# A change to a kernel

A Trainium2 kernel in raw Bass for eight cores. Each change is traced through the code before it is run; then its result is given, and at the end why.

## The inputs

The reference program's inputs, by name, type and shape, before any split over the cores:

~~~text
L0_attn_hidden_states: float32 [8, 2048, 1024]
L0_attn_Wq: float32 [256, 1024]
L0_attn_Wk: float32 [256, 1024]
L0_attn_Wv: float32 [1024, 1024]
L0_attn_Wo: float32 [1024, 1024]
L0_attn_g_weight: float32 [64]
L0_ffn_W1: float32 [4096, 1024]
L0_ffn_b1: float32 [4096]
L0_ffn_W2: float32 [1024, 4096]
L0_ffn_b2: float32 [1024]
~~~

## The kernel

This version passes the check below. Parts that the changes do not touch are left out, as marked.

~~~python
import contextlib
import math
import numpy as np
import concourse.bass as bass
import concourse.mybir as mybir
from concourse.bass_utils import run_bass_kernel_spmd
F32 = mybir.dt.float32
BF16 = mybir.dt.bfloat16
AF = mybir.ActivationFunctionType
ALU = mybir.AluOpType
AX = mybir.AxisListType.X
T = 2048
D = 1024
E = 64
FF = 4096
NT = 16
KD = 8
NI = 32
NJ = 32
SC = 1.0 / math.sqrt(32.0)
BI = 4.0 / math.sqrt(32.0)
# ... lines 22 to 30 stand in the diff
    return ("v", n) if n % 16 == 15 else ("vk", n)
def side_unit(i):
    B, ph = i // 4, i % 4
    if i < 16:
        base = 16 + 4 * (B - 1)
        if ph == 2:
            return ("qk", B + 1)
        if ph == 3:
            return ("qv" if B else "qg", B + 1)
        if B:
            return (("vv", base), ("v1", base + 2))[ph]
    elif B < 7 and ph in (1, 2):
        return (("qk", "qg")[ph - 1], B + 1)
    return None
def side_value(B):
    return 16 + 4 * (B - 2) + 3
def value_unit(n):
    if not 16 <= n < 28:
        return own_unit(n)
    m, r = divmod(n - 16, 4)
    return (("vv", n), ("vv", n - 1), ("v1", n), ("qv", m + 2))[r]
def square_unit(B):
    return ("qv" if 2 <= B <= 4 else "qg", B)
N_FIRST = 18
N_SETUP = 27
def unit_table():
    order = [("q", 0), ("k", 0), ("qg", 0)]
    for i in range(NI):
# ... lines 59 to 75 stand in the diff
D_DONE = []
for _kind, _n in UNITS:
# ... lines 78 to 109 stand in the diff
    wqk_d = nc.dram_tensor("wqk", [2, 128, KD, 256], F32, kind="ExternalInput").ap()
    wv_d = nc.dram_tensor("wv", [2, KD, 128, 512], F32, kind="ExternalInput").ap()
    wo_d = nc.dram_tensor("wo", [KD, 2, 128, 512], F32, kind="ExternalInput").ap()
    g_d = nc.dram_tensor("g128", [128, 1], F32, kind="ExternalInput").ap()
    w1_d = nc.dram_tensor("w1r", [16, 4, 128, 512], F32, kind="ExternalInput").ap()
    b1_d = nc.dram_tensor("b1r", [128, 32], F32, kind="ExternalInput").ap()
    w2_d = nc.dram_tensor("w2r", [16, 4, 128, 512], F32, kind="ExternalInput").ap()
    b2_d = nc.dram_tensor("b2r", [1, D], F32, kind="ExternalInput").ap()
    out_d = nc.dram_tensor("out", [T, D], F32, kind="ExternalOutput").ap()
    res_scr = nc.dram_tensor("res_scr", [T, D], F32, kind="Internal").ap()
    def at(name, shape, dt, off_kb):
        return nc.alloc_sbuf_tensor_at(name, shape, dt,
                                       offset=SBUF_BASE + int(off_kb * KB))
    xnT = at("xnT", [128, NT, KD, 128], BF16, 0)
    stg = at("stg", [128, 2, 2048], F32, 32)
    consts = at("consts", [128, 384], F32, 204)
    b2bc = at("b2bc", [128, D], BF16, 205.5)
    w1t = at("w1t", [128, 6, KD, 128], BF16, 48)
    hT = at("hT", [128, NJ, T], BF16, 76)
    w2t = ([at(f"w2t{u}", [128, 4, 512], BF16, 60 + 4 * u) for u in range(4)]
           + [at("w2t4", [128, 4, 512], BF16, 52),
              at("w2t5", [128, 4, 512], BF16, 56),
              at("w2t6", [128, 4, 512], BF16, 48)]
# ... lines 133 to 138 stand in the diff
    rst = at("rst", [128, 2, D], F32, 68)
    wqk = at("wqk_sb", [128, 2, KD, 256], BF16, 76)
    wv = at("wv_sb", [128, 2, KD, 512], BF16, 84)
    xr = at("xr", [128, 4, D], F32, 60)
    xn_tm = at("xn_tm", [128, 2, D], BF16, 200)
    ident = at("ident", [128, 128], BF16, 48)
    hio = at("hio", [128, 8], F32, 48.25)
    htmp = at("htmp", [128, 8], F32, 48.5)
    hmask = at("hmask", [128, 8], F32, 48.75)
    wo = at("wo_sb", [128, KD, D], BF16, 100)
    yT = at("yT", [128, NT, KD, 128], BF16, 116)
    qblk = at("qblk", [128, 2, 8, 512], BF16, 148)
    qkT = at("qkT", [128, 2, 2, 512], BF16, 164)
    vk = at("vk", [128, 2, 1024], BF16, 168)
    v2 = at("v2", [128, 12, 512], BF16, 48)
    kf0 = at("kf0", [128, 2, 8, 8, 16], BF16, 172)
    kf1 = at("kf1", [128, 2, 2, 128], BF16, 176)
# ... lines 156 to 174 left out
    C_S1, C_S2, C_TH, C_T1, C_T1N, C_T2, C_T2N = 5, 6, 7, 8, 9, 10, 11
    C_A1, C_A2 = 16, 32
# ... lines 177 to 184 left out
    C_ONES = 256
    def cc(col, n=1):
        return consts[:, col:col + n]
    nc.const_aps.register(F32, 0.0, cc(C_Z))
    nc.const_aps.register(F32, 1.0, cc(C_O))
    pSS = nc.alloc_psum_tensor("pSS", [128, 1024], F32)
    pST = nc.alloc_psum_tensor("pST", [128, 1024], F32)
    pY = nc.alloc_psum_tensor("pY", [128, 1024], F32)
# ... lines 193 to 205 stand in the diff
    class Ring:
        def __init__(self, name, k):
            self.s = [S(f"{name}{n}") for n in range(k)]
        def inc(self, dma, i):
# ... lines 210 to 217 stand in the diff
    sIO = S("sIO"); sMS = S("sMS"); sSU = S("sSU")
    sLB = S("sLB"); sLA = S("sLA"); sLS = S("sLS"); sLR = S("sLR"); sXN = S("sXN")
    pWU = S("pWU"); pYD = S("pYD"); pU = S("pU"); pH = S("pH")
    pTH = S("pTH"); pO = S("pO"); pT = S("pT")
    aT = S("aT"); aW = S("aW"); aYS = S("aYS"); aRS = S("aRS"); aS0 = S("aS0")
    sA1 = S("sA1"); sA1D = S("sA1D"); sA2 = S("sA2"); aG = S("aG")
    dQM = S("dQM"); dMK = S("dMK"); dW = S("dW"); dKF = S("dKF"); dRD = S("dRD"); dRC = S("dRC")
    dNM = S("dNM"); dS1 = S("dS1"); sTR = S("sTR"); sTH = S("sTH"); sTC = S("sTC")
    sWOG = S("sWOG"); sT1 = S("sT1"); sT2 = S("sT2"); sTA = S("sTA")
    dRB = S("dRB"); dRX = S("dRX"); dOE = S("dOE")
# ... lines 228 to 230 left out
    def unit_filled(e, key):
        e.wait_ge(pWU, UID[key] + 1)
    def unit_emptied(e, key):
        if EMPTIED_BY[key[0]] == "A":
            e.wait_ge(aW, A_DONE[UID[key]])
        else:
            e.wait_ge(dW, D_DONE[UID[key]])
    def bank_free(e, key):
        m = LAST_ON_PAIR[UID[key]]
        if m is not None:
            unit_emptied(e, UNITS[m])
    def q_ready(e, B):
        unit_emptied(e, ("qk" if B else "q", B))
    def k_ready(e, B):
        unit_emptied(e, ("qk" if B else "k", B))
    TURN = (pW, pSS, pST, pY)
    def turned(e, t):
# ... lines 248 to 260 stand in the diff
        q_ready(e, B)
        for h in heads:
            e.dma_start(out=qblk[16 * h:16 * h + 16, B % 2, h, :],
                        in_=qkT[16 * h:16 * h + 16, B % 2, 0, :]).then_inc(done, 16)
    def sync_stream(e):
# ... lines 266 to 282 stand in the diff
            x_in(t)
        e.dma_start(out=cc(C_G), in_=g_d).then_inc(dC, 16)
        e.dma_start(out=consts[:, C_B1:C_B1 + 32], in_=b1_d).then_inc(dC, 16)
        def q_raw(B):
            q_ready(e, B)
            for g in range(2):
                e.dma_start(out=qf1[64:128, B % 2, g, :],
                            in_=qkT[64 * g:64 * g + 64, B % 2, 0, :]).then_inc(dQR, 16)
        def y_out(i):
            e.wait_ge(dNM, i + 1)
            if i >= 2:
                dYT.wait_done(e, i - 2)
            dYT.inc(e.dma_start(
                out=yT[:, i % 16, 4 * (i // 16):4 * (i // 16) + 4, :],
                in_=ytm[:, i % 2, :].rearrange("p (b i) -> p b i", b=4, i=128),
                transpose=True), i)
        def res_out(c):
# ... lines 300 to 322 stand in the diff
                e.wait_ge(dOE, n - 1)
            dRL.inc(e.dma_start(out=res[:, n % 2, :],
                                in_=res_scr[t * 128:(t + 1) * 128,
                                            dh * 512:(dh + 1) * 512]), n)
            if n >= 2:
                e.wait_ge(dRX, n - 1)
            dXS.inc(e.dma_start(out=xs[:, n % 2, :],
                                in_=x_d[t * 128:(t + 1) * 128,
                                        dh * 512:(dh + 1) * 512]), n)
        def final_out(n):
            t, dh = (n % 16), n // 16
            e.wait_ge(dOE, n + 1)
            dO.inc(e.dma_start(out=out_d[t * 128:(t + 1) * 128,
                                         dh * 512:(dh + 1) * 512],
                               in_=osb[:, n % 2, :]), n)
        e.wait_ge(sT2, 14)
# ... lines 339 to 349 left out
    def gp_stream(e):
# ... lines 351 to 362 left out
        e.memset(qf1[:].rearrange("p a g t -> p (a g t)"), 1.0).then_inc(sMS, 1)
        e.memset(qblk[:, 1, :, :].rearrange("p h t -> p (h t)").bitcast(F32),
                 0.0).then_inc(sMS, 1)
        for t in range(3):
            dX.wait_done(e, t)
        e.dma_start(out=wqk[:, 0, :, :], in_=wqk_d[0]).then_inc(dQK[0], 16)
        dX.wait_done(e, 3)
        for n in range(2):
# ... lines 371 to 383 stand in the diff
                q_block(e, Q_BEFORE[(kind, u)], range(4, 8), dQP)
            before = [m for m in range(n) if STG[m] == STG[n]]
            if before:
                was, wu = LOADS[before[-1]]
                if was == "a1" and wu < len(A1_DVE):
                    e.wait_ge(sA1D, wu + 1)
# ... lines 390 to 396 stand in the diff
    def vec_stream(e):
        su = [0]
        def pub(ins):
            su[0] += 1
            ins.then_inc(sSU, 1)
        def fence():
            e.wait_ge(sSU, su[0])
        def ln_a(t):
            dX.wait_done(e, t)
            s6 = C_ST + 12 * (t % 2)
            e.bn_stats(cc(s6, 6), xr[:, t % 4, 0:512]).then_inc(sLB, 1)
            e.bn_stats(cc(s6 + 6, 6), xr[:, t % 4, 512:1024]).then_inc(sLB, 1)
            e.wait_ge(sLB, 2 * t + 2)
            e.bn_aggr(cc(C_MV + 2 * (t % 2), 2), cc(s6, 12)).then_inc(sLA, 1)
        def ln_b(t):
# ... lines 412 to 418 stand in the diff
            e.tensor_scalar(xn_tm[:, t % 2, :], xr[:, t % 4, :],
                            cc(C_MV + 2 * (t % 2)), cc(C_RC + t % 2),
                            ALU.subtract, ALU.mult).then_inc(sXN, 1)
        pub(e.memset(cc(C_EPS), 1e-5))
        pub(e.memset(cc(C_BI), BI))
        pub(e.memset(cc(C_Z), 0.0))
        pub(e.memset(cc(C_O), 1.0))
        pub(e.memset(consts[:, C_ONES:C_ONES + 128], 1.0))
        e.wait_ge(sIO, 2)
        t2 = tio[:].rearrange("p a b -> p (a b)")
        pub(e.tensor_single_scalar(ident[:], t2, 0.0, ALU.is_equal))
# ... lines 430 to 433 left out
        pub(e.tensor_single_scalar(tril[:], t2, 0.0, ALU.is_ge))
# ... lines 435 to 437 left out
        pub(e.tensor_reduce(Bh[:], Ix[:, :, 0:16], AX, ALU.add))
        pub(e.tensor_copy(L0[:, :, 0, :], Ix[:, :, 0:16]))
        ixw = Ix[:, :, 1:17]
        window = bass.AP(ixw.tensor, ixw.offset,
                         [list(ixw.ap[0]), [25, 8], [1, 7], [1, 16]])
        pub(e.tensor_tensor(L0[:, :, 1:8, :],
                            Ix[:, :, 0:16].unsqueeze(2).broadcast_to([128, 8, 7, 16]),
                            window, ALU.add))
        pub(e.tensor_tensor(L1[:], Ix[:, :, 0:8], Ix[:, :, 8:16], ALU.add))
# ... lines 447 to 452 left out
        assert su[0] == N_FIRST
        ln_a(0)
        ln_a(1)
        ln_b(0)
        ln_a(2)
        ln_b(1)
        ln_a(3)
        ln_b(2)
        ln_b(3)
# ... lines 462 to 480 left out
        pub(e.tensor_scalar(tril05[:], t2, 0.0, 0.5, ALU.is_ge, ALU.mult))
        assert su[0] == N_SETUP
        def empty_first(kind, half):
            unit_filled(e, (kind, 0))
            e.tensor_copy(qkT[:, 0, half, :], bank((kind, 0))).then_inc(dW, 1)
        def empty_qk(B):
            unit_filled(e, ("qk", B))
            e.tensor_copy(qkT[:, B % 2, :, :].rearrange("p a t -> p (a t)"),
                          banks(("qk", B))).then_inc(dW, 1)
        def features_k(i):
            b = i % 2
            unit_emptied(e, own_unit(i))
            kx = vk[:, b, 512:1024].rearrange("p (h f) -> p h f", h=8, f=64)
            k16 = kx[:, :, 0:16]
            p0 = list(k16.ap[0])
            e.tensor_tensor(kf0[:, b, :, 0, :], k16, kx[:, :, 48:64], ALU.mult)
# ... lines 497 to 507 left out
            q1 = list(o1.ap[0])
# ... lines 509 to 517 left out
        def rms_and_scale(i):
            b = i % 2
            e.wait_ge(aRS, i + 1)
            ri = cc(C_RI + 8 * b, 8)
            e.reciprocal(ri, cc(C_SR + 8 * b, 8)).then_inc(dRC, 1)
            if i >= 2:
                dYT.wait_done(e, i - 2)
            e.wait_ge(dRC, i + 1)
            e.tensor_tensor(
                ytm[:, b, :].rearrange("p (h f) -> p h f", h=8, f=E),
                pY[:, 512 * b:512 * b + 512].rearrange("p (h f) -> p h f", h=8, f=E),
                ri.unsqueeze(2).broadcast_to([128, 8, E]), ALU.mult).then_inc(dNM, 1)
        def empty_wo(i):
            c = i - 16
            unit_filled(e, ("wo", i))
            if c >= 2:
                dRS.wait_done(e, c - 2)
            e.tensor_copy(rst[:, c % 2, :], banks(("wo", i))).then_inc(dW, 1)
        def abs_sum(key, col):
# ... lines 537 to 542 stand in the diff
            e.wait_ge(sTH, n + 1)
            e.tensor_scalar(cc(col), cc(C_TH), 0.5, None, ALU.mult).then_inc(sTC, 1)
            e.tensor_scalar(cc(col + 1), cc(C_TH), -0.5, None,
                            ALU.mult).then_inc(sTC, 1)
            e.wait_ge(sTC, 2 * n + 2)
        tern = [0]
        def ternary(dst, key, col, done, part=slice(0, 2048)):
            load_done(e, key)
            src = stg[:, STG[LID[key]], part]
            dst = dst[:, part]
            e.tensor_single_scalar(dst, src, cc(col + 1), ALU.is_lt).then_inc(sTA, 1)
            tern[0] += 1
            e.wait_ge(sTA, tern[0])
            last = e.scalar_tensor_tensor(dst, src, cc(col), dst, ALU.is_gt,
# ... lines 557 to 559 left out
        def ternary1(u, part=slice(0, 2048)):
            if u >= 3:
                e.wait_ge(pH, 4 * (u - 2))
            s = (2 * u) % 6
            ternary(w1t[:, s:s + 2, :, :].rearrange("p s k f -> p (s k f)"),
                    ("t1", u), C_T1, sT1, part)
        def ternary2(u):
# ... lines 567 to 569 left out
            if u >= 4:
                e.wait_ge(pH, {4: 56, 5: 60}.get(u, 64))
            if u >= 14:
                e.wait_ge(pO, 16)
            ternary(w2t[u][:].rearrange("p j f -> p (j f)"), ("t2", u), C_T2, sT2)
        empty_first("q", 0)
        q_ready(e, 0)
        for h in range(8):
# ... lines 578 to 583 stand in the diff
            b = i % 2
            unit_emptied(e, ("s", i))
            e.tensor_tensor(Am[:, b, :, :], Am[:, b, :, :],
# ... lines 587 to 592 stand in the diff
            if i >= 1:
                rms_and_scale(i - 1)
            if (i + 1) % 16 < 15 and i + 1 < NI:
                features_k(i + 1)
            for t in ln_tiles(i)[:1]:
                ln_b(t)
            if i % 16 < 15:
                e.wait_ge(pU, updates(i))
                e.tensor_tensor(
                    st1[:].rearrange("p g (j f) -> p g j f", j=4, f=E),
# ... lines 603 to 610 stand in the diff
                n = A1_DVE.index(i)
                abs_sum(("a1", n), C_A1 + n)
            e.wait_ge(aYS, i + 1)
            e.tensor_reduce(cc(C_SS + 8 * b, 8),
                            ysq[:].rearrange("p (h f) -> p h f", h=8, f=E),
                            AX, ALU.add).then_inc(dRD, 1)
            for t in ln_tiles(i)[1:]:
# ... lines 618 to 624 stand in the diff
                                    ALU.mult).then_inc(sWOG, 1)
            if i == TH_SLOT - 1:
                e.wait_ge(sA1, len(A1_ACT))
                e.wait_ge(sA1D, len(A1_DVE))
                e.tensor_reduce(cc(C_S1), cc(C_A1, 16), AX, ALU.add).then_inc(sTR, 1)
            if i == TH_SLOT:
                unit_filled(e, ("th", 0))
                e.tensor_copy(cc(C_S1), bank(("th", 0))[:, 0:1]).then_inc(dW, 1)
                unit_emptied(e, ("th", 0))
                threshold(cc(C_S1), 0, C_T1)
            if i in (28, 29):
                ternary1(0, slice(1024 * (i - 28), 1024 * (i - 27)))
# ... lines 637 to 650 stand in the diff
        ternary2(1)
        ternary1(14)
        ternary2(2)
        ternary1(15)
        for u in range(3, 14):
            ternary2(u)
        e.wait_ge(dB2, 16)
        for n in range(32):
# ... lines 659 to 663 left out
            e.tensor_tensor(res[:, n % 2, :], res[:, n % 2, :],
                            b2bc[:, dh * 512:dh * 512 + 512], ALU.add).then_inc(dRB, 1)
            dXS.wait_done(e, n)
            e.wait_ge(dRB, n + 1)
            e.tensor_tensor(res[:, n % 2, :], res[:, n % 2, :], xs[:, n % 2, :],
                            ALU.add).then_inc(dRX, 1)
# ... lines 670 to 673 left out
            e.tensor_tensor(osb[:, n % 2, :], out_bank(n), res[:, n % 2, :],
                            ALU.add).then_inc(dOE, 1)
    def sca_stream(e):
        e.wait_ge(sSU, 4)
        e.activation(cc(C_J), cc(C_Z), AF.Sqrt)
        def ln_sqrt(t):
            e.wait_ge(sLA, t + 1)
            e.activation(cc(C_SD + t % 2), cc(C_MV + 2 * (t % 2) + 1), AF.Sqrt,
                         bias=cc(C_EPS)).then_inc(sLS, 1)
        def empty_own(n):
            key = own_unit(n)
            unit_filled(e, key)
            if key[0] == "vk":
                ins = e.copy(vk[:, n % 2, :], banks(key))
            elif key[0] == "v":
                ins = e.copy(vk[:, n % 2, 0:512], bank(key))
# ... lines 690 to 695 stand in the diff
                         banks(("q2", n)), AF.Square).then_inc(aW, 1)
        def empty_side(key):
            kind, n = key
            unit_filled(e, key)
            if kind == "vv":
                ins = e.copy(v2[:, n - 16:n - 14, :].rearrange("p c f -> p (c f)"),
                             banks(key))
            elif kind == "v1":
                ins = e.copy(v2[:, n - 16, :], bank(key))
            else:
                e.activation(qf1[0:32, n % 2, 0, :], bank(key)[0:32, :], AF.Square)
                ins = e.activation(qf1[32:64, n % 2, 1, :], bank(key)[32:64, :],
                                   AF.Square)
                if kind == "qv":
                    ins = e.copy(values(side_value(n)), bank(key, 1))
            ins.then_inc(aW, 1)
        def rms_sqrt(i):
            e.wait_ge(dRD, i + 1)
            e.activation(cc(C_SR + 8 * (i % 2), 8), cc(C_SS + 8 * (i % 2), 8), AF.Sqrt,
                         scale=1.0 / E, bias=cc(C_EPS)).then_inc(aRS, 1)
        def abs_sum(key, col, done):
            load_done(e, key)
            buf = stg[:, STG[LID[key]], :]
            e.activation(buf, buf, AF.Abs, accum_out=cc(col)).then_inc(done, 1)
        def turn_out(t):
            e.wait_ge(pT, t + 1)
            e.copy(xnT[:, t, :, :].rearrange("p k f -> p (k f)"),
                   TURN[t][:]).then_inc(aT, 1)
        ln_sqrt(0)
        for t in range(1, 4):
            ln_sqrt(t)
            turn_out(t - 1)
        turn_out(3)
        e.wait_ge(sMS, 3)
        empty_side(("qg", 0))
        for i in range(NI):
            b = i % 2
            unit_filled(e, ("s", i))
            e.activation(Am[:, b, :, :].rearrange("p h f -> p (h f)"),
# ... lines 735 to 741 stand in the diff
                empty_own(i + 1)
            for t in ln_tiles(i)[:1]:
                ln_sqrt(t)
            if i % 16 < 15:
                e.wait_ge(pU, updates(i))
# ... lines 747 to 760 stand in the diff
        e.wait_ge(dC, 32)
        for j in range(NJ):
            for p in range(2):
                g = 2 * j + p
# ... lines 765 to 772 stand in the diff
            for kd in range(KD):
                mm = e.matmul(dst, wqk[:, hf, kd, o:o + 128],
                              xnT[:, t0:t0 + 4, kd, :],
                              start=(kd == 0), stop=(kd == KD - 1))
# ... lines 777 to 783 stand in the diff
                mm = e.matmul(dst, xnT[:, c, kd, :], wv[:, hf, kd, :],
                              start=(kd == 0), stop=(kd == KD - 1))
            return mm
        def own(n):
            key = own_unit(n)
            B, c4 = n // 4, n % 4
            bank_free(e, key)
            if key[0] != "kx":
                mm = proj_v(bank(key), n)
            if key[0] != "v":
                k_ready(e, B)
                mm = e.matmul(bank(key, 1 if key[0] == "vk" else 0),
# ... lines 796 to 798 left out
            mm.then_inc(pWU, 1)
        def spread_q(n):
            key = ("q2", n)
            B, c4 = n // 4, n % 4
            bank_free(e, key)
            q_ready(e, B)
            for h in range(8):
                mm = e.matmul(banks(key)[:, 128 * h:128 * h + 128],
                              L0[:, h, :, :].rearrange("p o i -> p (o i)"),
# ... lines 808 to 813 stand in the diff
                e.wait_ge(dQK[0], 16)
                for t in range(4):
                    turned(e, t)
            proj_q_or_k(bank(key), 0, o).then_inc(pWU, 1)
        def side(key):
            kind, n = key
            bank_free(e, key)
            if kind == "qk":
                if n == 4:
                    e.wait_ge(dQK[1], 16)
# ... lines 824 to 826 left out
                mm = proj_q_or_k(bank(key, 1), n, 128)
            elif kind == "vv":
                proj_v(bank(key, 0), n)
                mm = proj_v(bank(key, 1), n + 1)
            elif kind == "v1":
                mm = proj_v(bank(key), n)
            else:
                q_ready(e, n)
                mm = e.matmul(bank(key)[0:64, :], L1[:].rearrange("p h i -> p (h i)"),
                              qkT[:, n % 2, 0, :], start=True, stop=True)
                if kind == "qv":
                    mm = proj_v(bank(key, 1), side_value(n))
            mm.then_inc(pWU, 1)
        def scores(i):
            B, c4 = i // 4, i % 4
            key = ("s", i)
            bank_free(e, key)
            if c4 == 0:
                if B == 0:
                    e.wait_ge(dQM, 8)
                else:
                    e.wait_ge(dQS, 64 * B)
                    e.wait_ge(dQP, 64 * B)
                k_ready(e, B)
            for n in range(2):
                mm = e.matmul(bank(key, n),
# ... lines 853 to 856 left out
            mm.then_inc(pWU, 1)
        def y_before(i):
            b, B, c4 = i % 2, i // 4, i % 4
            yb = pY[:, 512 * b:512 * b + 512]
            if i >= 2:
                e.wait_ge(dNM, i - 1)
            unit_emptied(e, value_unit(i))
# ... lines 864 to 867 left out
            unit_emptied(e, ("q2", i))
            if c4 == 0 or i % 16 == 1:
                unit_emptied(e, square_unit(B))
# ... lines 871 to 882 left out
        def y_within(i):
            b = i % 2
            yb = pY[:, 512 * b:512 * b + 512]
            e.wait_ge(dMK, i + 1)
            for h in range(8):
                mm = e.matmul(yb[:, E * h:E * h + E], Am[:, b, h, :],
                              values(i)[:, E * h:E * h + E], start=False, stop=True,
                              skip_group_check=True)
            mm.then_inc(pYD, 1)
        def update(i):
# ... lines 893 to 895 left out
            for h in range(8):
                e.matmul(pST[:, E * h:E * h + E],
                         kf0[:, b, h, :, :].rearrange("p o i -> p (o i)"),
                         values(i)[:, E * h:E * h + E], start=(first and h == 0),
                         stop=True, skip_group_check=True)
            for g in range(2):
                mm = e.matmul(pST[:, 512 + 256 * g:768 + 256 * g], kf1[:, b, g, :],
                              values(i)[:, 256 * g:256 * g + 256],
                              start=(first and g == 0), stop=True,
                              skip_group_check=True)
            mm.then_inc(pU, 1)
# ... lines 907 to 913 stand in the diff
                for k in range(KD):
                    mm = e.matmul(bank(key, dh), yT[:, c, k, :],
                                  wo[:, k, 512 * dh:512 * dh + 512],
                                  start=(k == 0), stop=(k == KD - 1))
# ... lines 918 to 929 stand in the diff
        for i in range(NI):
            more = i + 1 < NI
            scores(i)
            if i == 0:
# ... lines 934 to 939 stand in the diff
            if i % 16 < 15:
# ... lines 941 to 948 stand in the diff
                bank_free(e, ("th", 0))
# ... lines 950 to 976 stand in the diff
                        mm = e.matmul(ps[:, 512 * half:512 * half + 512],
                                      w1t[:, j % 6, kd, :],
                                      xnT[:, 4 * tb:4 * tb + 4, kd, :],
# ... lines 980 to 985 stand in the diff
        for j in range(2, NJ):
            up(j)
        def down_free(n):
            if n < 8:
                e.wait_ge(aG, 61 + n // 2)
            else:
                e.wait_ge(dOE, n - 7)
        def down(n, j):
# ... lines 994 to 997 left out
        for dh in range(2):
            n0 = 16 * dh
            for j in range(NJ):
                if j % 4 == 0:
                    e.wait_ge(sT2, 8 * dh + j // 4 + 1)
                for n in range(n0, n0 + 8):
                    if j == 0:
                        down_free(n)
                    mm = down(n, j)
                    if j == NJ - 1:
                        mm.then_inc(pO, 1)
            for n in range(n0 + 8, n0 + 16):
                down_free(n)
                for j in range(NJ):
                    mm = down(n, j)
                mm.then_inc(pO, 1)
# ... lines 1014 to 1021 left out
def kernel(L0_attn_hidden_states, L0_attn_Wq, L0_attn_Wk, L0_attn_Wv,
# ... lines 1023 to 1029 left out
    wq = f32(L0_attn_Wq).T.reshape(KD, 128, 2, 128)
    wk = f32(L0_attn_Wk).T.reshape(KD, 128, 2, 128)
    wqk = packed(np.concatenate([wq, wk], axis=3).transpose(2, 1, 0, 3))
    wv = packed(f32(L0_attn_Wv).T.reshape(KD, 128, 2, 512).transpose(2, 0, 1, 3))
    wo = packed(f32(L0_attn_Wo).T.reshape(KD, 128, 2, 512).transpose(0, 2, 1, 3))
    g128 = packed(np.tile(f32(L0_attn_g_weight), 2).reshape(128, 1))
    w1r = packed(f32(L0_ffn_W1).T.reshape(KD, 128, 16, 2, 128)
# ... lines 1037 to 1044 left out
    shared = {"wqk": wqk, "wv": wv, "wo": wo, "g128": g128, "w1r": w1r,
              "b1r": b1r, "w2r": w2r, "b2r": b2r}
    in_maps = [dict(shared, x=packed(x[c])) for c in range(8)]
    res = run_bass_kernel_spmd(nc, in_maps, core_ids=list(range(8)))
# ... lines 1049 to 1051 left out
~~~

## The check

Each version is built for the chip and then run in the instruction-level simulator with its race detector on. The run must end, and the outputs must be finite and agree with the reference within bounds. A version can fail by a data race, a semaphore race, a deadlock, NaN or inf, wrong values, a read of memory that it has not written, or a refusal by the build. The simulator fills memory that was never written with NaN and refuses most reads of bytes that still belong to an earlier tile. The race detector takes semaphore waits and drains, with what follows from them, as order. Queue order serves between TensorE's matmuls and transposes, except in the row-tile case below; on another engine it does not order a compute instruction's write after an earlier compute instruction's read, whatever the distance. It also counts as data races, when nothing orders them, two engines on one PSUM bank and 32-partition quadrant, reads included; two matmuls from different row tiles of one tiling mode into one bank and quadrant; and two Pool instructions in which different Q7 cores both read or both write the same 16 partitions, the cores being counted from each operand's start partition. A wait on an engine's compute instruction covers its earlier compute instructions. Most reads of SBUF or PSUM bytes last written under another tensor's name are refused, padding included.

## Change 1, to the kernel above

~~~diff
--- before.py
+++ after.py
@@ -22,9 +22,20 @@
 KB = 1024
 SBUF_BASE = 16512
 EMPTIED_BY = {"q": "D", "k": "D", "qk": "D", "qg": "A", "qv": "A", "s": "A",
-              "vk": "A", "v": "A", "kx": "A", "q2": "A", "vv": "A", "v1": "A",
+              "vk": "A", "v": "A", "kx": "A", "q2": "A", "vv": "A", "v1": "A", "t": "A",
               "wo": "D", "th": "D"}
 TH_SLOT = 26
+TH2_J = 20
+def ln_tiles(i):
+    if i == 0:
+        return (5,)
+    if i == 1:
+        return (6, 7)
+    return (i + 6,) if i <= 9 else ()
+def turned_first(i):
+    return (i + 4,) if i in (1, 2) else (i + 5,) if 3 <= i <= 10 else ()
+def turned_late(i):
+    return {0: (4,), 2: (7,)}.get(i, ())
 def own_unit(n):
     if 16 <= n < 28:
         return ("kx", n)
@@ -59,17 +70,19 @@
         order += [("s", i)]
         if i == 0:
             order += [("vk", 0)]
+        order += [("t", t) for t in turned_first(i)]
         if i + 1 < NI:
             order += [own_unit(i + 1)]
             if (i + 1) % 16:
                 order += [("q2", i + 1)]
-        if i >= 18:
-            order += [("wo", i - 2)]
+        order += [("t", t) for t in turned_late(i)]
+        if i >= 19:
+            order += [("wo", i - 3)]
         if side_unit(i) is not None:
             order += [side_unit(i)]
         if i == TH_SLOT:
             order += [("th", 0)]
-    return order + [("wo", 30), ("wo", 31)]
+    return order + [("wo", 29), ("wo", 30), ("wo", 31)]
 UNITS = unit_table()
 UID = {u: n for n, u in enumerate(UNITS)}
 A_DONE = []
@@ -78,32 +91,30 @@
     A_DONE.append((A_DONE[-1] if A_DONE else 0) + (EMPTIED_BY[_kind] == "A"))
     D_DONE.append((D_DONE[-1] if D_DONE else 0) + (EMPTIED_BY[_kind] == "D"))
 PAIR_NO = [(n - UID[("s", 31)]) % 2 for n in range(len(UNITS))]
-PAIR_NO[UID[("wo", 30)]] = PAIR_NO[UID[("wo", 31)]] = 1
-assert PAIR_NO[UID[("wo", 29)]] == 1
+assert PAIR_NO[UID[("wo", 28)]] == 1
+PAIR_NO[UID[("wo", 29)]] = 1
+PAIR_NO[UID[("wo", 30)]] = 0
+PAIR_NO[UID[("wo", 31)]] = 2
 LAST_ON_PAIR = [max([m for m in range(n) if PAIR_NO[m] == PAIR_NO[n]], default=None)
                 for n in range(len(UNITS))]
-LOADS = [("a1", n) for n in range(16)] + [("t1", n) for n in range(3)]
-for _m in range(8):
-    LOADS += [("t1", 3 + _m), ("a2", 2 * _m), ("a2", 2 * _m + 1)]
-LOADS += [("t1", 11), ("t1", 12), ("t2", 0), ("t1", 13), ("t2", 1),
-          ("t1", 14), ("t2", 2), ("t1", 15)]
+LOADS = [("a1", n) for n in range(16)] + [("t1", n) for n in range(13)]
+LOADS += [("t2", 0), ("t1", 13), ("t2", 1), ("t1", 14), ("t2", 2), ("t1", 15)]
 LOADS += [("t2", n) for n in range(3, 16)]
 LID = {x: n for n, x in enumerate(LOADS)}
 STG = [n % 2 for n in range(len(LOADS))]
 STG[LID[("t2", 14)]] = 1
 STG[LID[("t2", 15)]] = 1
 ORD = [STG[:n + 1].count(STG[n]) for n in range(len(LOADS))]
-Q_BEFORE = {("a1", 2): 2, ("a1", 4): 3, ("a1", 8): 4, ("a1", 12): 5, ("t1", 0): 6,
-            ("t1", 2): 7}
+Q_BEFORE = {("a1", 2): 3, ("a1", 6): 4, ("a1", 9): 5, ("a1", 13): 6, ("t1", 1): 7}
 T_PE = 4
-A1_DVE = list(range(9, 16))
-A1_ACT = list(range(16, 25))
+A1_DVE = list(range(10, 16))
+A1_ACT = list(range(16, 26))
 def updates(i):
     return i + 1 if i < 15 else i
 def pair_of(g):
     if g < 4:
-        return ("SS", "ST")[g % 2]
-    return ("Y", "W", "SS", "ST")[g % 4]
+        return ("SS", "ST", "ST", "W")[g]
+    return ("SS", "ST", "W", "Y")[g % 4]
 def build_program():
     nc = bass.Bass("TRN2", target_bir_lowering=False)
     x_d = nc.dram_tensor("x", [T, D], F32, kind="ExternalInput").ap()
@@ -133,6 +144,7 @@
            + [at(f"w2t{7 + u}", [128, 4, 512], BF16, 4 * u) for u in range(7)]
            + [at("w2t14", [128, 4, 512], BF16, 64)]
            + [at("w2t15", [128, 4, 512], BF16, 60)])
+    stg2 = at("stg2", [128, 2, 2048], F32, 188)
     xs = at("xs", [128, 2, 512], F32, 28)
     res = at("res", [128, 2, 512], F32, 32)
     osb = at("osb", [128, 2, 512], F32, 36)
@@ -193,13 +205,13 @@
     pW = nc.alloc_psum_tensor("pW", [128, 1024], F32)
     PAIR = {"SS": pSS, "ST": pST, "Y": pY, "W": pW}
     def out_bank(n):
-        t = (pY, pY, pW, pW, pSS, pSS, pST, pST)[n % 8]
+        t = (pSS, pSS, pST, pST, pW, pW, pY, pY)[n % 8]
         return t[:, 512 * (n % 2):512 * (n % 2) + 512]
     def bank(key, half=0):
-        t = (pSS, pW)[PAIR_NO[UID[key]]]
+        t = (pSS, pW, pY)[PAIR_NO[UID[key]]]
         return t[:, 512 * half:512 * half + 512]
     def banks(key):
-        return (pSS, pW)[PAIR_NO[UID[key]]][:]
+        return (pSS, pW, pY)[PAIR_NO[UID[key]]][:]
     ctx = contextlib.ExitStack()
     def S(name):
         return ctx.enter_context(nc.semaphore(name))
@@ -210,8 +222,8 @@
             dma.then_inc(self.s[i % len(self.s)], 16)
         def wait_done(self, e, i):
             e.wait_ge(self.s[i % len(self.s)], 16 * (i // len(self.s) + 1))
-    dC = S("dC"); dB2 = S("dB2"); dX = Ring("dX", 4); dXT = Ring("dXT", 2)
-    dQK = [S("dQK0"), S("dQK1")]; dV0 = [S("dV0a"), S("dV0b")]; dV1 = S("dV1"); dWO = S("dWO")
+    dC = S("dC"); dB2 = S("dB2"); dX = Ring("dX", 4); dA2 = Ring("dA2", 2)
+    dQK = [S("dQK0"), S("dQK1")]; dV0 = [S("dV0a"), S("dV0b")]; dV1 = [S("dV1a"), S("dV1b")]; dWO = S("dWO")
     dQS = S("dQS"); dQP = S("dQP"); dQR = S("dQR"); dYT = Ring("dYT", 2); dXS = Ring("dXS", 2)
     dRS = Ring("dRS", 2); dRL = Ring("dRL", 2); dO = Ring("dO", 2)
     dL = [S("dL0"), S("dL1")]
@@ -248,13 +260,7 @@
         if t < T_PE:
             e.wait_ge(aT, t + 1)
         else:
-            dXT.wait_done(e, t - T_PE)
-    def ln_tiles(i):
-        if i <= 2:
-            return (4 + 2 * i, 5 + 2 * i)
-        if i <= 8:
-            return (i + 7,)
-        return ()
+            unit_emptied(e, ("t", t))
     def values(n):
         return v2[:, n - 16, :] if 16 <= n < 28 else vk[:, n % 2, 0:512]
     def q_block(e, B, heads, done):
@@ -266,17 +272,12 @@
         def x_in(t):
             dX.inc(e.dma_start(out=xr[:, t % 4, :],
                                in_=x_d[t * 128:(t + 1) * 128, :]), t)
-        def xn_out(t):
+        def x_next(t):
             e.wait_ge(sXN, t + 1)
-            if t >= T_PE:
-                if t >= T_PE + 2:
-                    dXT.wait_done(e, t - T_PE - 2)
-                dXT.inc(e.dma_start(
-                    out=xnT[:, t, :, :],
-                    in_=xn_tm[:, t % 2, :].rearrange("p (b i) -> p b i", b=KD, i=128),
-                    transpose=True), t - T_PE)
-            if t <= 1:
-                e.wait_ge(dV0[t], 16)
+            if t == 0:
+                e.wait_ge(dQK[0], 16)
+            elif t <= 2:
+                e.wait_ge(dV0[t - 1], 16)
             if t + 4 < NT:
                 x_in(t + 4)
         for t in range(4):
@@ -300,23 +301,32 @@
             unit_emptied(e, ("wo", 16 + c))
             dRS.inc(e.dma_start(out=res_scr[c * 128:(c + 1) * 128, :],
                                 in_=rst[:, c % 2, :]), c)
-        for t in range(4):
-            xn_out(t)
+        for t in range(3):
+            x_next(t)
         e.wait_ge(sMS, 4)
         q_raw(0)
+        for t in (3, 4):
+            x_next(t)
         for i in range(NI):
             if i >= 1:
                 y_out(i - 1)
             for t in ln_tiles(i):
-                xn_out(t)
+                x_next(t)
             if side_unit(i) is not None and side_unit(i)[0] == "qk":
                 q_block(e, i // 4 + 1, range(4), dQS)
                 q_raw(i // 4 + 1)
-            if i >= 18:
-                res_out(i - 18)
+            if i >= 19:
+                res_out(i - 19)
         y_out(31)
-        for c in (14, 15):
-            res_out(c)
+        dYT.wait_done(e, 31)
+        for n in range(16):
+            if n < 3:
+                res_out(13 + n)
+            if n >= 2:
+                e.wait_ge(sA2, n - 1)
+            dA2.inc(e.dma_start(
+                out=stg2[:, n % 2, :].rearrange("p (m f) -> p m f", m=4, f=512),
+                in_=w2_d[n].rearrange("m p f -> p m f")), n)
         def res_in(n):
             t, dh = (n % 16), n // 16
             if n >= 2:
@@ -371,13 +381,25 @@
             e.dma_start(out=wv[:, 0, 4 * n:4 * n + 4, :],
                         in_=wv_d[0, 4 * n:4 * n + 4].rearrange("k p f -> p k f")
                         ).then_inc(dV0[n], 16)
-        e.wait_ge(sXN, 8)
-        e.dma_start(out=wv[:, 1, :, :],
-                    in_=wv_d[1].rearrange("k p f -> p k f")).then_inc(dV1, 16)
+        def slot(i):
+            e.wait_ge(dMK, i + 1)
+        for n in range(2):
+            slot(n)
+            e.dma_start(out=wv[:, 1, 4 * n:4 * n + 4, :],
+                        in_=wv_d[1, 4 * n:4 * n + 4].rearrange("k p f -> p k f")
+                        ).then_inc(dV1[n], 16)
         q_block(e, 1, range(4, 8), dQP)
+        for n, i in enumerate((3, 4, 5, 7)):
+            if i == 7:
+                q_block(e, 2, range(4, 8), dQP)
+            slot(i)
+            e.dma_start(
+                out=wo[:, 2 * n:2 * n + 2, :].rearrange("p k (h f) -> p (k h) f",
+                                                        h=2, f=512),
+                in_=wo_d[2 * n:2 * n + 2].rearrange("k h p f -> p (k h) f")
+            ).then_inc(dWO, 16)
+        slot(8)
         e.dma_start(out=wqk[:, 1, :, :], in_=wqk_d[1]).then_inc(dQK[1], 16)
-        e.dma_start(out=wo[:].rearrange("p k (h f) -> p (k h) f", h=2, f=512),
-                    in_=wo_d.rearrange("k h p f -> p (k h) f")).then_inc(dWO, 16)
         e.dma_start(out=b2bc[:], in_=b2_d.broadcast_to([128, D])).then_inc(dB2, 16)
         for n, (kind, u) in enumerate(LOADS):
             if (kind, u) in Q_BEFORE:
@@ -390,7 +412,7 @@
                 elif was == "a1":
                     e.wait_ge(sA1, wu + 1 - len(A1_DVE))
                 else:
-                    e.wait_ge({"a2": sA2, "t1": sT1, "t2": sT2}[was], wu + 1)
+                    e.wait_ge({"t1": sT1, "t2": sT2}[was], wu + 1)
             src = w1_d[u] if kind in ("a1", "t1") else w2_d[u]
             e.dma_start(out=stg[:, STG[n], :].rearrange("p (m f) -> p m f", m=4, f=512),
                         in_=src.rearrange("m p f -> p m f")).then_inc(dL[STG[n]], 16)
@@ -412,7 +434,7 @@
             e.wait_ge(sLS, t + 1)
             e.reciprocal(cc(C_RC + t % 2), cc(C_SD + t % 2)).then_inc(sLR, 1)
             if t >= T_PE + 2:
-                dXT.wait_done(e, t - T_PE - 2)
+                unit_filled(e, ("t", t - 2))
             elif t >= 2:
                 e.wait_ge(pT, t - 1)
             e.wait_ge(sLR, t + 1)
@@ -537,6 +559,10 @@
             load_done(e, key)
             e.tensor_reduce(cc(col), stg[:, STG[LID[key]], :], AX, ALU.add,
                             apply_absolute_value=True).then_inc(sA1D, 1)
+        def abs_sum2(n):
+            dA2.wait_done(e, n)
+            e.tensor_reduce(cc(C_A2 + n), stg2[:, n % 2, :], AX, ALU.add,
+                            apply_absolute_value=True).then_inc(sA2, 1)
         def threshold(src, n, col):
             e.tensor_scalar(cc(C_TH), src, 1.0 / (FF * D), 1e-8, ALU.mult,
                             ALU.max).then_inc(sTH, 1)
@@ -578,6 +604,7 @@
             e.tensor_scalar(qblk[:, 0, h, :], qkT[:, 0, 0, :], hmask[:, h:h + 1], None,
                             ALU.mult).then_inc(dQM, 1)
         empty_first("k", 1)
+        ln_a(4)
         e.wait_ge(sMS, 2)
         for i in range(NI):
             B = i // 4
@@ -587,6 +614,7 @@
                             tril[:].unsqueeze(1).broadcast_to([128, 8, 128]),
                             ALU.mult).then_inc(dMK, 1)
             if i == 0:
+                ln_b(4)
                 features_k(0)
             for t in ln_tiles(i)[:1]:
                 ln_a(t)
@@ -603,8 +631,8 @@
                     pST[:, 512:1024].rearrange("p (g j f) -> p g j f", g=2, j=4, f=E),
                     m1[:].unsqueeze(3).broadcast_to([128, 2, 4, E]),
                     ALU.mult).then_inc(dS1, 1)
-            if i >= 18:
-                empty_wo(i - 2)
+            if i >= 19:
+                empty_wo(i - 3)
             if side_unit(i) is not None and side_unit(i)[0] == "qk":
                 empty_qk(B + 1)
             if i in A1_DVE:
@@ -618,7 +646,7 @@
                 ln_a(t)
                 ln_b(t)
             if i in (16, 17):
-                e.wait_ge(dWO, 16)
+                e.wait_ge(dWO, 64)
                 e.wait_ge(dC, 32)
                 for k in range(4 * (i - 16), 4 * (i - 16) + 4):
                     e.tensor_scalar(wo[:, k, :], wo[:, k, :], cc(C_G), None,
@@ -637,14 +665,18 @@
             if i in (30, 31):
                 ternary1(1, slice(1024 * (i - 30), 1024 * (i - 29)))
         rms_and_scale(31)
-        empty_wo(30)
-        empty_wo(31)
-        for u in range(2, 12):
+        for i in (29, 30, 31):
+            empty_wo(i)
+        ternary1(2)
+        for u in range(3, 11):
             ternary1(u)
+            abs_sum2(2 * (u - 3))
+            abs_sum2(2 * (u - 3) + 1)
+        ternary1(11)
         e.wait_ge(sA2, 16)
         e.tensor_reduce(cc(C_S2), cc(C_A2, 16), AX, ALU.add).then_inc(sTR, 1)
         e.wait_ge(pTH, 1)
-        threshold(pY[:, 0:1], 1, C_T2)
+        threshold(PAIR[pair_of(2 * TH2_J)][:, 0:1], 1, C_T2)
         ternary1(12)
         ternary2(0)
         ternary1(13)
@@ -690,6 +722,10 @@
             else:
                 ins = e.copy(vk[:, n % 2, 512:1024], bank(key))
             ins.then_inc(aW, 1)
+        def empty_turned(t):
+            unit_filled(e, ("t", t))
+            e.copy(xnT[:, t, :, :].rearrange("p k f -> p (k f)"),
+                   banks(("t", t))).then_inc(aW, 1)
         def features_q(n):
             unit_filled(e, ("q2", n))
             e.activation(qf0[:, n % 2, :, :].rearrange("p h f -> p (h f)"),
@@ -735,7 +771,10 @@
                          banks(("s", i)), AF.Square, bias=cc(C_BI),
                          scale=SC).then_inc(aW, 1)
             if i == 0:
+                ln_sqrt(4)
                 empty_own(0)
+            for t in turned_first(i):
+                empty_turned(t)
             if i >= 1:
                 rms_sqrt(i - 1)
             if i + 1 < NI:
@@ -747,14 +786,16 @@
                 e.mul(st0[:], pST[:, 0:512], 1.0 / 32).then_inc(aS0, 1)
             if (i + 1) % 16 and i + 1 < NI:
                 features_q(i + 1)
+            for t in turned_late(i):
+                empty_turned(t)
             if i in A1_ACT:
                 n = len(A1_DVE) + A1_ACT.index(i)
                 abs_sum(("a1", n), C_A1 + n, sA1)
-            if side_unit(i) is not None and side_unit(i)[0] != "qk":
-                empty_side(side_unit(i))
             e.wait_ge(pYD, i + 1)
             e.activation(ysq[:], pY[:, 512 * b:512 * b + 512],
                          AF.Square).then_inc(aYS, 1)
+            if side_unit(i) is not None and side_unit(i)[0] != "qk":
+                empty_side(side_unit(i))
             for t in ln_tiles(i)[1:]:
                 ln_sqrt(t)
         rms_sqrt(31)
@@ -765,8 +806,6 @@
                 e.wait_ge(pH, g + 1)
                 e.activation(hT[:, j, 1024 * p:1024 * p + 1024], PAIR[pair_of(g)][:],
                              AF.Gelu, bias=cc(C_B1 + j)).then_inc(aG, 1)
-            if 2 <= j < 18:
-                abs_sum(("a2", j - 2), C_A2 + j - 2, sA2)
     def ten_stream(e):
         def proj_q_or_k(dst, B, o):
             hf, t0 = B // 4, 4 * (B % 4)
@@ -777,7 +816,7 @@
             return mm
         def proj_v(dst, n):
             hf, c = n // 16, n % 16
-            for sem in (dV0, [dV1])[hf]:
+            for sem in (dV0, dV1)[hf]:
                 e.wait_ge(sem, 16)
             turned(e, c)
             for kd in range(KD):
@@ -808,6 +847,16 @@
                               qkT[:, B % 2, 0, 128 * c4:128 * c4 + 128],
                               start=True, stop=True)
             mm.then_inc(pWU, 1)
+        def turn(dst, t):
+            e.wait_ge(sXN, t + 1)
+            for kd in range(KD):
+                mm = e.matmul(dst[:, 128 * kd:128 * kd + 128],
+                              xn_tm[:, t % 2, 128 * kd:128 * kd + 128], ident[:],
+                              start=True, stop=True)
+            return mm
+        def turn_unit(t):
+            bank_free(e, ("t", t))
+            turn(banks(("t", t)), t).then_inc(pWU, 1)
         def first(kind, o):
             key = (kind, 0)
             if kind == "q":
@@ -907,7 +956,12 @@
         def proj_out(i):
             key = ("wo", i)
             c = i - 16
-            bank_free(e, key)
+            if i == 30:
+                e.wait_ge(aG, 1)
+            elif i == 31:
+                e.wait_ge(dNM, 32)
+            else:
+                bank_free(e, key)
             dYT.wait_done(e, i)
             e.wait_ge(sWOG, KD)
             for dh in range(2):
@@ -918,12 +972,7 @@
             mm.then_inc(pWU, 1)
         e.wait_ge(sSU, N_FIRST)
         for t in range(T_PE):
-            e.wait_ge(sXN, t + 1)
-            for kd in range(KD):
-                mm = e.matmul(TURN[t][:, 128 * kd:128 * kd + 128],
-                              xn_tm[:, t % 2, 128 * kd:128 * kd + 128], ident[:],
-                              start=True, stop=True)
-            mm.then_inc(pT, 1)
+            turn(TURN[t][:], t).then_inc(pT, 1)
         first("q", 0)
         first("k", 128)
         side(("qg", 0))
@@ -934,6 +983,8 @@
                 own(0)
                 own(1)
                 e.wait_ge(sSU, N_SETUP)
+            for t in turned_first(i):
+                turn_unit(t)
             y_before(i)
             if more and i:
                 own(i + 1)
@@ -941,8 +992,11 @@
                 update(i)
             if (i + 1) % 16 and more:
                 spread_q(i + 1)
-            if i >= 18:
-                proj_out(i - 2)
+            for t in turned_late(i):
+                turn_unit(t)
+            y_within(i)
+            if i >= 19:
+                proj_out(i - 3)
             if side_unit(i) is not None:
                 side(side_unit(i))
             if i == TH_SLOT:
@@ -950,27 +1004,24 @@
                 e.wait_ge(sTR, 1)
                 e.matmul(bank(("th", 0))[:, 0:1], consts[:, C_ONES:C_ONES + 128],
                          cc(C_S1), start=True, stop=True).then_inc(pWU, 1)
-            y_within(i)
         def up(j):
             e.wait_ge(sT1, j // 2 + 1)
             for p in range(2):
                 g = 2 * j + p
                 if g == 0:
                     unit_emptied(e, ("s", 31))
-                elif 2 <= g < 4:
-                    e.wait_ge(aG, g - 1)
-                elif g == 4:
-                    e.wait_ge(dNM, 32)
-                elif g == 5:
-                    unit_emptied(e, ("wo", 31))
-                elif g >= 6:
-                    e.wait_ge(aG, g - 3)
-                if j == 20 and p == 0:
+                elif g == 2:
+                    e.wait_ge(aG, 2)
+                elif g in (3, 4, 7):
+                    unit_emptied(e, ("wo", {3: 29, 4: 30, 7: 31}[g]))
+                elif g >= 5:
+                    e.wait_ge(aG, g - (2 if g < 7 else 3))
+                ps = PAIR[pair_of(g)]
+                if j == TH2_J and p == 0:
                     e.wait_ge(sTR, 2)
-                    e.matmul(pY[:, 0:1], consts[:, C_ONES:C_ONES + 128], cc(C_S2),
+                    e.matmul(ps[:, 0:1], consts[:, C_ONES:C_ONES + 128], cc(C_S2),
                              start=True, stop=True).then_inc(pTH, 1)
                     e.wait_ge(sTH, 2)
-                ps = PAIR[pair_of(g)]
                 for half in range(2):
                     tb = 2 * p + half
                     for kd in range(KD):
@@ -980,6 +1031,7 @@
                                       start=(kd == 0), stop=(kd == KD - 1))
                 mm.then_inc(pH, 1)
         up(0)
+        proj_out(29)
         proj_out(30)
         up(1)
         proj_out(31)
~~~

### Trace

1. The hunks, in order.
   - Tables: new unit kind `"t"` (emptied by ACT), `TH2_J`, and new `ln_tiles`, `turned_first`, `turned_late`. `wo` goes from lag 2 to lag 3, and the last three `wo` units move to pairs 1, 0 and 2 (pW, pSS, pY).
   - Loads: `a2` leaves `LOADS`. `Q_BEFORE`, `A1_DVE`, `A1_ACT` and `pair_of` change.
   - SBUF/PSUM: `stg2` at 188 KB (16 KB), `out_bank` order, `bank`/`banks` gain pY.
   - Semaphores: `dXT` removed, `dA2` ring and two `dV1` added.
   - SP: `x_next` replaces `xn_out`, so the DMA transpose into xnT is gone. `w2` blocks now load into `stg2`.
   - Pool: weight loads paced by `dMK`.
   - DVE: `ln_b` waits on `("t", t - 2)`; `abs_sum2` and `ln_a(4)`/`ln_b(4)` added.
   - ACT: `empty_turned` added, side units emptied after `ysq`.
   - PE: `turn`/`turn_unit` for tiles 4 to 15, `y_within` earlier, tail bank waits rewritten.

2. Do the unit orders agree? For i=4 the table gives s4, t9, own 5, q2 5, vv16. PE issues `scores(4)`, `turn_unit(9)`, `own(5)`, `spread_q(5)`, `side(("vv",16))`. ACT empties s4, t9, own 5, q2 5, then the side unit. They match. At i=0, s0, vk0, vk1, q2 1, t4 also match. The counts in `A_DONE` therefore name the right instructions.

3. Do tiles reach xnT before projection? Turns run t4 (i=0), t5 (i=1), t6 and t7 (i=2), t8 (i=3), up to t15 (i=10). `own(i + 1)` uses tile i+1, already turned. `("qk",1)` at i=2 needs tiles 4 to 7, and t7 is late at i=2, before `side`. `("qk",2)` at i=6 needs 8 to 11, with t11 first at i=6. Sound.

4. Is xn_tm overwritten early? `ln_b(6)` reuses slot 0 after `unit_filled(("t",4))`. `ln_b(7)` waits for t5, issued at PE i=1 and needing only `sXN` 6 from DVE i=0. `ln_b(15)` at i=9 waits for t13 (PE i=8). No cycle and no overwrite.

5. Does pacing on Pool stall? `q_block(3)` precedes a1 2, with a1 0 and a1 1 already loaded; qk3 is emptied at i=10 before `abs_sum`. q4 needs a1 5, whose slot is free after a1 3 at i=13; qk4 comes at i=14 and scores(16) later. q7 follows t1 0 (a1 14 done at i=24), qk7 empties at i=25, scores(28) later. Every wait is met.

6. Tail banks. g0 is SS and g1 is ST. `wo` 29 on pW waits for `wo` 28. `wo` 30 on pSS waits `aG` 1 (gelu of g0). `wo` 31 on pY waits `dNM` 32. g2 (ST) waits `aG` 2, g3 (W) `wo` 29, g4 (SS) `wo` 30, g5 (ST) `aG` 3, g6 (W) `aG` 4, g7 (Y) `wo` 31. From g8, `aG` g-3 is exactly the gelu of g-4. The threshold matmul uses pair_of(40), SS, after `aG` 37, and PE holds for `sTH` 2 before rewriting it. Closed.

7. `stg2` spans 188 to 204 KB, which is hT rows j=28 to 31. Can gelu overwrite it while it is read? PE at j=20 waits `sTR` 2, and DVE gives that after `sA2` 16, so rows 28 to 31 come later. On the front side, `dYT.wait_done(e, 31)` follows `dNM` 32. The transposing read of ytm slot 0 by `y_out(30)` increments the ring's other semaphore, and the Trainium skill's DMA page says completion is not FIFO per issuing engine. The first `stg2` load passes `res_out(13)`, which implies only `dYT` 29. The address of ytm is among lines left out, so this stays open and later in time.

8. What does the new `turn` read? It uses `xn_tm[:, t % 2, ...]` and `ident[:]`. Previously only tiles 0 to 3 used `ident`, all before the main loop; now t4 to t15 use it through i=10. The printed placement is `ident = at("ident", [128, 128], BF16, 48)`, bytes 48 to 48.25 KB, untouched by the diff. Who else writes there? `v2 = at("v2", [128, 12, 512], BF16, 48)` starts at the same byte. `side_unit(4)`: B=1, ph=0, base=16, giving `("vv", 16)`. ACT then runs `e.copy(v2[:, n - 16:n - 14, :]...)` with n=16, writing 48 to 50 KB, all of `ident`.

9. Does that write meet a live reader? t9 at i=4 is issued on PE before `side(("vv",16))`; ACT's `unit_filled` on vv16 covers it, so t9 reads a good identity. The next units are s5, then t10 (`turned_first(5)` = 10). Pairs alternate, so vv16 and t10 share a pair with s5 between on the other, and LAST_ON_PAIR of t10 is vv16. `bank_free(e, ("t",10))` therefore waits until ACT has emptied vv16. The order is fixed: `ident` is overwritten, then t10 reads it.

10. Is `ident` rewritten in between? The printed write is the setup `pub(e.tensor_single_scalar(ident[:], t2, 0.0, ALU.is_equal))`, before the loop. PE only waits `sSU`, which does not restore it. So at i=5 the matmul of t10 takes bytes last written under v2's name. If the read went through, tiles 10 to 15 would be multiplied by values of token block 16 instead of being transposed.

11. Weighing. The `ident` read is certain on every schedule, ordered rather than racing, and met at i=5. The ytm question rests on an unseen address and arises only after i=31. The forecast is a refused read of another tensor's data when t10 is turned.

Verdict before the run: it reads memory that it has not written, or goes out of bounds (chance of passing: 4 in 100).

### Result

The version read memory that it had not written, or went out of bounds.

~~~text
RuntimeError: Attempt to read data for sbuf tensor ident_74 (id: 37) accessed memory that's potentially conflicting with
  - v2_83 (line 132, 
~~~

## Trying a fix

Steps 8 to 10 found this: the message's `ident_74` and `v2_83` are two of the tensors placed at 48 KB, and its text is cut after "(line 132, ". `ident` must now survive until tile 15 is turned; moving `v2` by 0.25 KB leaves `ident` where tiles 4 to 9 read it.

~~~diff
--- before.py
+++ after.py
@@ -163,5 +163,5 @@
     qkT = at("qkT", [128, 2, 2, 512], BF16, 164)
     vk = at("vk", [128, 2, 1024], BF16, 168)
-    v2 = at("v2", [128, 12, 512], BF16, 48)
+    v2 = at("v2", [128, 12, 512], BF16, 48.25)
     kf0 = at("kf0", [128, 2, 8, 8, 16], BF16, 172)
     kf1 = at("kf1", [128, 2, 2, 128], BF16, 176)
@@ -319,4 +319,5 @@
                 res_out(i - 19)
         y_out(31)
+        dYT.wait_done(e, 30)
         dYT.wait_done(e, 31)
         for n in range(16):
~~~

`v2` then spans 48.25 to 60.25 KB. Its overlap with `xr` lies in slot 11, written for block 27 at i=15, after the tile 12 read; `w2t0` comes after the loop. A left-out tensor there is a smaller risk. The added wait names the transfer whose read of `ytm` slot 0 step 7 left as a question before `stg2` is loaded, and that transfer was already issued, so it cannot deadlock. The late tail, which the failed run never reached, is the main remaining risk. Chance of passing: 77 in 100.

The patched version passed the check.

The run confirms that the two hunks together pass; no chip ran the patched version. Moving `v2` cures the fault and keeps the turns on PE. It gives up only the free use of 60 to 60.25 KB while slot 11 is live. The added `dYT.wait_done(e, 30)` rests on the left-out address of `ytm`. No run tested it alone, so it may order more than needed.

## Why change 1 failed

The deciding rule comes from the check: most reads of bytes last written under another name are refused, this matmul's read of `ident` included, and `bank_free` fixes the order without making the read good. Before the change, `ident` served tiles 0 to 3 alone, all turned before the main loop, and later tiles went by the transposing DMA; that protected the shared bytes. The message does not name the instruction; tile 10 is likely the reader.

A chip would be harmed too: the code shows tiles 10 to 15 multiplied by the values that `("vv", 16)` left there (not run).

The trace in hindsight. The forecast before the first run was right, and steps 8 and 9 decided it. One detail of step 10 is false: the bytes do not hold values of a token block 16, since `hf, c = n // 16, n % 16` makes unit 16 token tile 0 with the second half of `wv`; the conclusion does not depend on it. Step 7's doubt about `y_out(30)` rested on the left-out address of `ytm`. The patched version waits for that transfer, so its pass does not show whether the doubt was founded.

To carry over. When a change prolongs the use of a setup constant, list every tensor placed over its bytes and find the first write to them before the constant's new last read.
